# Pacing the indirect row gathers on the GpSimd queue by their landing semaphores

A Trainium2 kernel in raw Bass, reviewed for correctness before it was run.

## The reference

~~~python
import numpy as np
import jax
import jax.numpy as jnp
def _softmax(x, axis=-1):
    return jax.nn.softmax(x, axis=axis)
def _gelu(x):
    return jax.nn.gelu(x, approximate=True)
def _silu(x):
    return jax.nn.silu(x)
def _sigmoid(x):
    return jax.nn.sigmoid(x)
def _layernorm(x, axis=-1, eps=1e-05):
    m = jnp.mean(x, axis=axis, keepdims=True)
    v = jnp.var(x, axis=axis, keepdims=True)
    return (x - m) / jnp.sqrt(v + eps)
def _scatter_add(tgt, idx, src, axis=0):
    return tgt.at[idx].add(src)
def _segment_sum(src, seg, n):
    return jax.ops.segment_sum(src, seg, n)
kernel_name = 'mk_gnn_preln_d4_gnn_r8_4585ca'
def setup_inputs(seed: int=0):
    np.random.seed(seed)
    _w = jnp.asarray
    def _rec_inputs():
        import jax
        import jax.numpy as jnp
        _gk = jax.random.key(seed)
        x = -0.000202 + 1 * jax.random.normal(jax.random.fold_in(_gk, 1), (12500, 64), jnp.float32)
        _s = jax.random.randint(jax.random.fold_in(_gk, 2), (100000,), 0, 12500, jnp.int32)
        _d = jax.random.randint(jax.random.fold_in(_gk, 3), (100000,), 0, 12500, jnp.int32)
        _loop = jnp.arange(12500, dtype=jnp.int32)
        src = jnp.concatenate([_s, _d, _loop])
        dst = jnp.concatenate([_d, _s, _loop])
        _o = jnp.argsort(dst, stable=True)
        src = src[_o]
        dst = dst[_o]
        edge_attr_64 = -8.16379e-05 + 0.999858 * jax.random.normal(jax.random.fold_in(_gk, 12), (212500, 64), jnp.float32)
        return (x, src, dst, edge_attr_64)
    x, src, dst, edge_attr_64 = _rec_inputs()
    def _L0_gnn_setup():
        import jax, jax.numpy as jnp
        import numpy as np
        N_NODES = 12500
        N_EDGES = 200000
        D_FEAT = 64
        key = jax.random.key(seed)
        k1, k2, k3, k4 = jax.random.split(key, 4)
        features = jax.random.normal(k1, (N_NODES, D_FEAT), dtype=jnp.float32)
        W = jax.random.uniform(k2, (D_FEAT,), dtype=jnp.float32)
        src = jax.random.randint(k3, (N_EDGES,), 0, N_NODES, dtype=jnp.int32)
        dst = jax.random.randint(k4, (N_EDGES,), 0, N_NODES, dtype=jnp.int32)
        return {'features': features, 'W': W, 'src': src, 'dst': dst}
    _L0_gnn_all = _L0_gnn_setup()
    _L0_gnn_in = {k: v for k, v in _L0_gnn_all.items() if k in ('W',)}
    del _L0_gnn_all
    def _L1_gnn_setup():
        import jax, jax.numpy as jnp
        import numpy as np
        N_NODES = 12500
        N_EDGES = 200000
        IN_C, HID_C, OUT_C = (64, 128, 64)
        def _glorot(key, shape):
            fan_in, fan_out = (shape[1], shape[0])
            s = jnp.sqrt(6.0 / (fan_in + fan_out))
            return jax.random.uniform(key, shape, jnp.float32, -s, s)
        def _sage_conv(x, src, dst, W_l, b, W_r, n_nodes):
            msg = x[src]
            agg = jax.ops.segment_sum(msg, dst, num_segments=n_nodes)
            cnt = jax.ops.segment_sum(jnp.ones((src.shape[0],), x.dtype), dst, num_segments=n_nodes)
            agg = agg / jnp.maximum(cnt, 1.0)[:, None]
            return agg @ W_l.T + b + x @ W_r.T
        key = jax.random.key(seed)
        ks = jax.random.split(key, 8)
        x = jax.random.normal(ks[0], (N_NODES, IN_C), jnp.float32)
        edge_index = jax.random.randint(ks[1], (2, N_EDGES), 0, N_NODES, jnp.int64)
        return {'x': x, 'edge_index': edge_index, 'W1_l': _glorot(ks[2], (HID_C, IN_C)), 'b1': jnp.zeros((HID_C,), jnp.float32), 'W1_r': _glorot(ks[3], (HID_C, IN_C)), 'W2_l': _glorot(ks[4], (OUT_C, HID_C)), 'b2': jnp.zeros((OUT_C,), jnp.float32), 'W2_r': _glorot(ks[5], (OUT_C, HID_C))}
    _L1_gnn_all = _L1_gnn_setup()
    _L1_gnn_in = {k: v for k, v in _L1_gnn_all.items() if k in ('W1_l', 'b1', 'W1_r', 'W2_l', 'b2', 'W2_r')}
    del _L1_gnn_all
    def _L2_gnn_setup():
        import jax, jax.numpy as jnp
        import numpy as np
        N_NODES = 12500
        def _segment_softmax(e, dst, num_segments):
            m = jax.ops.segment_max(e, dst, num_segments=num_segments)
            m = jnp.where(jnp.isfinite(m), m, 0.0)
            ex = jnp.exp(e - m[dst])
            denom = jax.ops.segment_sum(ex, dst, num_segments=num_segments)
            return ex / denom[dst]
        key = jax.random.key(seed)
        ks = jax.random.split(key, 8)
        N, E, Din, Dout = (N_NODES, 200000, 64, 64)
        node_h = jax.random.normal(ks[0], (N, Din), jnp.float32)
        edge_h = jax.random.normal(ks[1], (E, Din), jnp.float32)
        src = jax.random.randint(ks[2], (E,), 0, N, dtype=jnp.int32)
        dst = jax.random.randint(ks[3], (E,), 0, N, dtype=jnp.int32)
        s = float(np.sqrt(2.0 / (Din + Dout)))
        W_fc = jax.random.normal(ks[4], (Dout, Din), jnp.float32) * s
        W_fcr = jax.random.normal(ks[5], (Dout, Din), jnp.float32) * s
        loop_W = jax.random.normal(ks[6], (Dout, Dout), jnp.float32) * s
        return {'node_h': node_h, 'edge_h': edge_h, 'src': src, 'dst': dst, 'W_fc': W_fc, 'W_fcr': W_fcr, 'loop_W': loop_W}
    _L2_gnn_all = _L2_gnn_setup()
    _L2_gnn_in = {k: v for k, v in _L2_gnn_all.items() if k in ('W_fc', 'W_fcr', 'loop_W')}
    del _L2_gnn_all
    def _L3_gnn_setup():
        import jax, jax.numpy as jnp
        import numpy as np
        N = 12500
        E = 125000
        IN_DIM = 64
        OUT_DIM = 64
        key = jax.random.key(seed)
        k1, k2, k3, k4 = jax.random.split(key, 4)
        x = jax.random.normal(k1, (N, IN_DIM), dtype=jnp.float32)
        edge_index = jax.random.randint(k2, (2, E), 0, N, dtype=jnp.int64)
        bound = 1.0 / np.sqrt(IN_DIM)
        W = jax.random.uniform(k3, (OUT_DIM, IN_DIM), dtype=jnp.float32, minval=-bound, maxval=bound)
        b = jax.random.uniform(k4, (OUT_DIM,), dtype=jnp.float32, minval=-bound, maxval=bound)
        return {'x': x, 'edge_index': edge_index, 'W': W, 'b': b}
    _L3_gnn_all = _L3_gnn_setup()
    _L3_gnn_in = {k: v for k, v in _L3_gnn_all.items() if k in ('W', 'b')}
    del _L3_gnn_all
    return {'x': x, 'src': src, 'dst': dst, 'edge_attr_64': edge_attr_64, 'L0_gnn_W': _L0_gnn_in['W'], 'L1_gnn_W1_l': _L1_gnn_in['W1_l'], 'L1_gnn_b1': _L1_gnn_in['b1'], 'L1_gnn_W1_r': _L1_gnn_in['W1_r'], 'L1_gnn_W2_l': _L1_gnn_in['W2_l'], 'L1_gnn_b2': _L1_gnn_in['b2'], 'L1_gnn_W2_r': _L1_gnn_in['W2_r'], 'L2_gnn_W_fc': _L2_gnn_in['W_fc'], 'L2_gnn_W_fcr': _L2_gnn_in['W_fcr'], 'L2_gnn_loop_W': _L2_gnn_in['loop_W'], 'L3_gnn_W': _L3_gnn_in['W'], 'L3_gnn_b': _L3_gnn_in['b']}
def reference(x, src, dst, edge_attr_64, L0_gnn_W, L1_gnn_W1_l, L1_gnn_b1, L1_gnn_W1_r, L1_gnn_W2_l, L1_gnn_b2, L1_gnn_W2_r, L2_gnn_W_fc, L2_gnn_W_fcr, L2_gnn_loop_W, L3_gnn_W, L3_gnn_b):
    import jax
    import jax.numpy as jnp
    def _L0_gnn_ref(features, W, src, dst):
        import jax, jax.numpy as jnp
        import numpy as np
        N_NODES = 12500
        N_EDGES = 200000
        D_FEAT = 64
        h = features * W
        msgs = jnp.take(h, src, axis=0)
        out = jax.ops.segment_sum(msgs, dst, num_segments=N_NODES)
        return out
    def _L1_gnn_ref(x, edge_index, W1_l, b1, W1_r, W2_l, b2, W2_r):
        import jax, jax.numpy as jnp
        import numpy as np
        N_NODES = 12500
        N_EDGES = 200000
        IN_C, HID_C, OUT_C = (64, 128, 64)
        def _glorot(key, shape):
            fan_in, fan_out = (shape[1], shape[0])
            s = jnp.sqrt(6.0 / (fan_in + fan_out))
            return jax.random.uniform(key, shape, jnp.float32, -s, s)
        def _sage_conv(x, src, dst, W_l, b, W_r, n_nodes):
            msg = x[src]
            agg = jax.ops.segment_sum(msg, dst, num_segments=n_nodes)
            cnt = jax.ops.segment_sum(jnp.ones((src.shape[0],), x.dtype), dst, num_segments=n_nodes)
            agg = agg / jnp.maximum(cnt, 1.0)[:, None]
            return agg @ W_l.T + b + x @ W_r.T
        src, dst = (edge_index[0], edge_index[1])
        n = x.shape[0]
        h = _sage_conv(x, src, dst, W1_l, b1, W1_r, n)
        h = jax.nn.relu(h)
        out = _sage_conv(h, src, dst, W2_l, b2, W2_r, n)
        return jnp.squeeze(out)
    def _L2_gnn_ref(node_h, edge_h, src, dst, W_fc, W_fcr, loop_W):
        import jax, jax.numpy as jnp
        import numpy as np
        N_NODES = 12500
        def _segment_softmax(e, dst, num_segments):
            m = jax.ops.segment_max(e, dst, num_segments=num_segments)
            m = jnp.where(jnp.isfinite(m), m, 0.0)
            ex = jnp.exp(e - m[dst])
            denom = jax.ops.segment_sum(ex, dst, num_segments=num_segments)
            return ex / denom[dst]
        N = node_h.shape[0]
        h = node_h @ W_fc.T
        eh = edge_h @ W_fcr.T
        alpha = _segment_softmax(eh, dst, N)
        z = h[src]
        agg = jax.ops.segment_sum(alpha * (z + eh), dst, num_segments=N)
        deg = jax.ops.segment_sum(jnp.ones((dst.shape[0],), h.dtype), dst, num_segments=N)
        h_new = jnp.where((deg > 0)[:, None], agg + h @ loop_W, h)
        return jax.nn.relu(h_new)
    def _L3_gnn_ref(x, edge_index, W, b):
        import jax, jax.numpy as jnp
        import numpy as np
        N = 12500
        E = 125000
        IN_DIM = 64
        OUT_DIM = 64
        i = edge_index[0]
        j = edge_index[1]
        msg = x[j] @ W.T + b
        n = x.shape[0]
        out = jax.ops.segment_sum(msg, i, num_segments=n)
        deg = jax.ops.segment_sum(jnp.ones((i.shape[0],), dtype=msg.dtype), i, num_segments=n)
        deg = jnp.maximum(deg, 1.0)[:, None]
        return out / deg
    edge_index = jnp.stack([src, dst])
    h = jnp.maximum(_layernorm(x, axis=-1), 0.0)
    x = x + _L0_gnn_ref(h, L0_gnn_W, src, dst)
    h = jnp.maximum(_layernorm(x, axis=-1), 0.0)
    x = x + _L1_gnn_ref(h, edge_index, L1_gnn_W1_l, L1_gnn_b1, L1_gnn_W1_r, L1_gnn_W2_l, L1_gnn_b2, L1_gnn_W2_r)
    h = jnp.maximum(_layernorm(x, axis=-1), 0.0)
    x = x + _L2_gnn_ref(h, edge_attr_64, src, dst, L2_gnn_W_fc, L2_gnn_W_fcr, L2_gnn_loop_W)
    h = jnp.maximum(_layernorm(x, axis=-1), 0.0)
    x = x + _L3_gnn_ref(h, edge_index, L3_gnn_W, L3_gnn_b)
    return x
_drawn_inputs = setup_inputs
def setup_inputs(seed=0):
    import zlib
    import numpy as np
    out = dict(_drawn_inputs(seed))
    spreads = {'L1_gnn_b1': (0.0, 0.373), 'L1_gnn_b2': (0.0, 0.322)}
    factors = {'L3_gnn_b': 3.337}
    for name, (base, spread) in spreads.items():
        noise = np.random.default_rng([zlib.crc32(name.encode()), seed]).standard_normal(out[name].shape)
        drawn = base * np.exp(spread * noise) if base else spread * noise
        out[name] = jnp.asarray(drawn.astype(out[name].dtype))
    for name, factor in factors.items():
        out[name] = (out[name] * factor).astype(out[name].dtype)
    return out
~~~

## The kernel before

This version passed the check below.

Parts that the change does not touch are left out, as marked.

~~~python
import numpy as np
import concourse.bass as bass
from concourse import mybir
from contextlib import ExitStack
P = 128
N, F, E, HID = 12500, 64, 212500, 128
T = -(-N // P)
CH = 4
GE = CH * P
G = -(-E // GE)
SLOTS = 8
UN = 2 * SLOTS
GI = G // UN
G2 = G // 2
HB = 1088
HL = T * HB
LEAD = HL - G2 * GE
F1, F3 = F + 1, 3 * F
XR = 4
OHB = 8
TAB = 8
AR = 99 * P
FB = 7
KS = 9
BIG = 3.0e38
assert G % (2 * UN) == 0 and T % 2 == 0 and T % FB == 0 and 0 < LEAD and HB == 8 * P + F
def gnn_kernel(nc, x, first_dst, dst_blk, dst_cols, src_cols, src_rows, ea2, w0, w1, b1, w2, b2, wfcr, wfc, wfc_t,
               loop_w, w3b, out):
    fp32, bf16, i32, u32 = mybir.dt.float32, mybir.dt.bfloat16, mybir.dt.int32, mybir.dt.uint32
    ALU = mybir.AluOpType
    ACT = mybir.ActivationFunctionType
    AX = mybir.AxisListType
    ds = bass.ds
    ctx = ExitStack()
    with ctx:
        def sb(name, shape, dt=fp32):
            return ctx.enter_context(nc.sbuf_tensor(name, shape, dt))
        def sem(name):
            return ctx.enter_context(nc.semaphore(name))
        def dram(name, shape, dt=fp32):
            return nc.dram_tensor(name, shape, dt, kind="Internal").ap()
        tables = [dram(f"table{i}", (T * P, F3), bf16) for i in range(3)] + [dram("table3", (T * P, F))]
        pm_d = dram("pm_d", (T, P, HB))
        gate_d = dram("gate_d", (2, HL + 64), bf16)
        ex_d = dram("ex_d", (2, HL, 2 * F))
        accs = [dram(f"acc{i}", (AR, F1)) for i in range(TAB)]
        xs = sb("xs", [P, T, F])
        hk = sb("hk", [P, T, F])
        dcol = sb("dcol", [P, G * CH])
        scol = sb("scol", [P, G * CH])
        idx = sb("idx", [P, G * CH], i32)
        prior = sb("prior", [P, G * CH])
        dinv = sb("dinv", [P, T])
        has = sb("has", [P, T])
        nhas = sb("nhas", [P, T])
        last = sb("last", [1, T + 1], i32)
        iota = sb("iota", [P, P])
        tpos = sb("tpos", [P, T])
        trisb = sb("trisb", [P, P])
        ident = sb("ident", [P, P])
        ones = sb("ones", [P, P])
        oneb = sb("oneb", [P, 2], bf16)
        zb = sb("zb", [P, 512], bf16)
        epsc = sb("epsc", [P, 1])
        spare = sb("spare", [P, 1])
        w0s = sb("w0s", [P, F])
        b2s = sb("b2s", [P, F])
        b1s = sb("b1s", [HID, 1])
        w1s = sb("w1s", [2 * F, HID])
        w2s = sb("w2s", [HID, 2 * F])
        wbd = sb("wbd", [P, P])
        wzu = sb("wzu", [F, 2 * F])
        wts = sb("wts", [F, F])
        lws = sb("lws", [F, F])
        w3s = sb("w3s", [F1, F])
        ringb = sb("ringb", [P, SLOTS * CH * F3], bf16)
        ring = ringb[:, :].rearrange("p (s k c) -> p s k c", s=SLOTS, k=CH)
        ring3 = ringb[:, :].bitcast(fp32)[:, 0:SLOTS * CH * F].rearrange("p (s k c) -> p s k c", s=SLOTS, k=CH)
        stage = sb("stage", [P, 2, SLOTS * CH], i32)
        ohs = sb("ohs", [P, OHB * GE], bf16)
        ohb = ohs[:, :].rearrange("p (s k e) -> p s k e", s=OHB, k=CH)
        ohf = ohs[:, :].bitcast(fp32)[:, 0:GE].rearrange("p (k e) -> p k e", k=CH)
        exr = sb("exr", [P, XR, CH, F3])
        big = sb("big", [P, 17408])
        def part(at, n):
            return big[:, at:at + n]
        ea = [part(h * HB, HB) for h in range(2)]
        pm = [part((2 + h) * HB, HB) for h in range(2)]
        gate = [part(4 * HB + h * (HB // 2), HB // 2).bitcast(bf16) for h in range(2)]
        mx, xe = part(5 * HB, HB), part(6 * HB, HB)
        exo = [part(7 * HB + h * 2 * KS * P, 2 * KS * P).rearrange("p (h m c) -> p h m c", h=2, m=2 * KS) for h in range(2)]
        h3 = part(0, T * F1).rearrange("p (t c) -> p t c", c=F1)
        at = T * F1
        pay = part(at, SLOTS * CH * F1).rearrange("p (s c) -> p s c", s=SLOTS)
        at += SLOTS * CH * F1
        same = part(at, 2 * GE).rearrange("p (s e) -> p s e", s=2)
        at += 2 * GE
        pick = part(at, GE)
        fin0 = T * F1
        fin = [part(fin0 + h * TAB * FB * F1, TAB * FB * F1) for h in range(2)]
        at = 7 * HB + 4 * KS * P
        srcb = part(at, XR * GE).bitcast(i32).rearrange("p (s e) -> p s e", s=XR)
        at += XR * GE
        junk = part(at, GE)
        at += GE
        to = part(at, G * CH)
        assert at + G * CH <= 17408
        h0 = part(0, T * F).rearrange("p (t c) -> p t c", c=F)
        tb0 = part(T * F, T * F3 // 2).bitcast(bf16).rearrange("p (t c) -> p t c", c=F3)
        dst_i = ringb[:, :].bitcast(i32)[:, 0:G * CH]
        dst_b = exr[:, :, :, :].rearrange("p s k c -> p (s k c)")[0:T, 0:2 * (HB + 2)].bitcast(i32).rearrange(
            "p (h e) -> p h e", h=2)
        gate_b = sb("gate_b", [T, 2, HB + 2], bf16)
        GP = G // 4
        g0i, g0f, thr = sb("g0i", [GP, 4], i32), sb("g0f", [GP, 4]), sb("thr", [P, T])
        below = sb("below", [GP, 4, T])
        idx4 = prior[:, :].bitcast(i32)
        carry = sb("carry", [P, 1])
        fac = sb("fac", [P, FB])
        aT = [sb(f"aT{h}", [F1, P]) for h in range(2)]
        dsum = sb("dsum", [P, FB * F1])
        st6 = sb("st6", [P, 6])
        mv = sb("mv", [P, 2])
        sd = sb("sd", [P, 1])
        rs = sb("rs", [P, 1])
        yc = sb("yc", [P, F])
        catw = sb("catw", [P, 2 * F])
        hT = sb("hT", [P, P])
        hidT = sb("hidT", [P, P])
        hrow = sb("hrow", [P, F])
        tr = [sb(f"tr{h}", [P, F3], bf16) for h in range(2)]
        trow = [sb(f"trow{h}", [P, F]) for h in range(2)]
        tmp = [sb(f"tmp{i}", [P, F]) for i in range(4)]
        pair = ctx.enter_context(nc.psum_tensor("pair", [P, 2 * 512], fp32))
        bank = [pair[:, 0:512], pair[:, 512:1024]]
        fixed = ctx.enter_context(nc.psum_tensor("fixed", [P, 512], fp32))
        iotat = [fixed[:, h * P:(h + 1) * P] for h in range(2)]
        tri = fixed[:, 2 * P:3 * P]
        wide = ctx.enter_context(nc.psum_tensor("wide", [P, 3 * 512], fp32))
        flip = [ctx.enter_context(nc.psum_tensor(f"flip{i}", [P, 512], fp32))[:, :] for i in range(2)]
        eh = wide[:, 0:HB]
        pick_ps = wide[:, 0:512]
        fcols = [(0, 512), (512, 512), (1024, HB - 1024)]
        s_const, s_settled, s_in, s_prep = sem("s_const"), sem("s_settled"), sem("s_in"), sem("s_prep")
        s_sq, s_cnt, s_last = sem("s_sq"), sem("s_cnt"), sem("s_last")
        s_tab0 = sem("s_tab0")
        s_tab = [None] + [[sem(f"s_tab{p}_{h}") for h in range(2)] for p in (1, 2, 3)]
        s_din, s_gate, s_zero, s_wz = sem("s_din"), sem("s_gate"), sem("s_zero"), sem("s_wz")
        s_carry = sem("s_carry")
        landed = [sem(f"landed{i}") for i in range(SLOTS)]
        staged = [sem(f"staged{i}") for i in range(2)]
        exl = [sem(f"exl{i}") for i in range(XR)]
        srl = [sem(f"srl{i}") for i in range(XR)]
        def sems(p, names):
            return {n: sem(f"{n}_{p}") for n in names.split()}
        common = "rows_ready slots_free oh_ready oh_free sums_ready sums_used step "
        q = [sems(0, common + "mvar root h_done"),
             sems(1, common + "catT hT_rdy hid hid_rdy lin lin_used u_done"),
             sems(2, common + "mvar root hTp hT_rdy zz zz_used z_done dup pidx"),
             sems(3, common + "mvar root ex_free h_done"),
             sems(4, "oh_ready oh_free same_rdy src_rdy pick_rdy rows_done pay_rdy pay_free stage_free iota_rdy")]
        f_ld = [sem(f"f_ld{h}") for h in range(2)]
        f_mm, f_scan = sem("f_mm"), sem("f_scan")
        f_st = [sem(f"f_st{h}") for h in range(2)]
        b_ld = [sem(f"b_ld{h}") for h in range(2)]
        b_mm, b_scan, b_carry, b_sub, b_ex, b_xe, b_tp, b_cp = [
            sem(n) for n in "b_mm b_scan b_carry b_sub b_ex b_xe b_tp b_cp".split()]
        b_st = [sem(f"b_st{h}") for h in range(2)]
        s_acc = [sem(f"s_acc{h}") for h in range(2)]
        s_ld8 = [sem(f"s_ld8{h}") for h in range(2)]
        z_sum, z_tp, z_cp, z_mm, z_out, z_fac = [sem(n) for n in "z_sum z_tp z_cp z_mm z_out z_fac".split()]
        s_out = sem("s_out")
        NIN = 15
        NB = 5
        N0, N1, N2, N3 = 11, 7, 8, 11
        def settle(eng):
            eng.sem_inc(s_settled, 1)
        def tile_range(eng, t):
            settle(eng)
            a = eng.value_load(last[0:1, ds(t, 1)], min_val=0, max_val=G - 1)
            b = eng.value_load(last[0:1, ds(t + 1, 1)], min_val=0, max_val=G - 1)
            return a, b
        def visits(eng, t, visit):
            a, b = tile_range(eng, t)
            visit(a, a + t, False)
            with eng.If(a < b):
                with eng.Fori(a, b) as g:
                    visit(g + 1, g + t + 1, True)
        marks = {}
        ctx.enter_context(nc.allow_non_contiguous_dma(reason="a few hundred single elements"))
        block = ctx.enter_context(nc.Block())
        @block.gpsimd
        def _(pool):
            pool.memset(ident[:, :], 0.0).then_inc(s_const, 1)
            pool.memset(trisb[:, :], 1.0).then_inc(s_const, 1)
            pool.memset(ones[:, :], 1.0).then_inc(s_const, 1)
            pool.memset(oneb[:, :], 1.0).then_inc(s_const, 1)
            pool.memset(prior[:, :], 0.0).then_inc(s_const, 1)
            pool.memset(epsc[:, :], 1e-5).then_inc(s_const, 1)
            pool.memset(zb[:, :], 0.0).then_inc(s_const, 1)
            pool.memset(wbd[:, :], 0.0).then_inc(s_const, 1)
            pool.iota(iota[:, :], pattern=[[1, P]], base=0, channel_multiplier=0,
                      allow_small_or_imprecise_dtypes=True).then_inc(s_const, 1)
            pool.iota(tpos[:, :], pattern=[[P, T]], base=0, channel_multiplier=0,
                      allow_small_or_imprecise_dtypes=True).then_inc(s_const, 1)
            pool.iota(thr[:, :], pattern=[[P, T]], base=P, channel_multiplier=0,
                      allow_small_or_imprecise_dtypes=True).then_inc(s_const, 1)
            pool.iota(spare[:, :], pattern=[[0, 1]], base=N, channel_multiplier=1,
                      allow_small_or_imprecise_dtypes=True).then_inc(s_const, 1)
            pool.wait_ge(s_const, 12)
            pool.affine_select(out=ident[:, :], in_=ident[:, :], compare_op=ALU.not_equal, fill=1.0, base=0,
                               pattern=[[-1, P]], channel_multiplier=1).then_inc(s_const, 1)
            pool.affine_select(out=trisb[:, :], in_=trisb[:, :], compare_op=ALU.is_gt, fill=0.0, base=0,
                               pattern=[[-1, P]], channel_multiplier=1).then_inc(s_const, 1)
            for p in range(4):
                s = q[p]
                pool.sem_inc(s["slots_free"], SLOTS)
                if p == 0:
                    pool.wait_ge(s_tab0, 16)
                else:
                    for h in range(2):
                        pool.wait_ge(s_tab[p][h], 16 * (T // 2))
                with pool.Fori(0, GI) as i:
                    for u in range(UN):
                        st, slot = divmod(u, SLOTS)
                        if slot == 0:
                            pool.wait_ge(staged[st], i * 16 + 16 * (GI * p + 1))
                        pool.wait_ge(s["slots_free"], i * UN + u + 1)
                        settle(pool)
                        for k in range(CH):
                            c = slot * CH + k
                            to_row = ring3[:, slot, k, :] if p == 3 else ring[:, slot, k, :]
                            pool.indirect_dma_start(
                                out=to_row, out_offset=None, in_=tables[p],
                                in_offset=bass.IndirectOffsetOnAxis(ap=stage[:, st, c:c + 1].bitcast(u32), axis=0),
                            ).then_inc(landed[slot], 16)
            s = q[4]
            pool.wait_ge(s_zero, 16 * TAB)
            with pool.Fori(0, GI) as i:
                for u in range(UN):
                    st, slot = divmod(u, SLOTS)
                    if slot == 0:
                        pool.wait_ge(staged[st], i * 16 + 16 * (GI * 4 + 1))
                    pool.wait_ge(s_acc[u % 2], i * (CH * 16 * SLOTS) + CH * 16 * (u // 2))
                    pool.sem_inc(s["pay_free"], 1)
                    if slot == 1:
                        pool.sem_inc(s["stage_free"], 1)
                    pool.wait_ge(s["pay_rdy"], i * UN + u + 1)
                    settle(pool)
                    for k in range(CH):
                        c = slot * CH + k
                        pool.indirect_dma_start(
                            out=accs[CH * (u % 2) + k],
                            out_offset=bass.IndirectOffsetOnAxis(ap=stage[:, st, c:c + 1].bitcast(u32), axis=0),
                            in_=pay[:, slot, k * F1:(k + 1) * F1], in_offset=None, compute_op=ALU.add,
                        ).then_inc(s_acc[u % 2], 16)
        @block.sync
        def _(sp):
            sp.dma_start(xs[:, :, :], x).then_inc(s_in, 16)
            sp.dma_start(idx[:, :], src_cols).then_inc(s_in, 16)
            sp.dma_start(g0i[:, :], first_dst).then_inc(s_in, 16)
            sp.dma_start(w0s[:, :], w0.partition_broadcast(P)).then_inc(s_in, 16)
            sp.dma_start(b2s[:, :], b2.partition_broadcast(P)).then_inc(s_in, 16)
            sp.dma_start(b1s[:, :], b1).then_inc(s_in, 16)
            sp.dma_start(dst_i, dst_cols).then_inc(s_in, 16)
            for dst, src in ((w1s, w1), (w2s, w2), (wts, wfc), (lws, loop_w), (w3s, w3b)):
                sp.dma_start(dst[:, :], src).then_inc(s_in, 16)
            sp.dma_start(wzu[:, 0:F], wfc_t).then_inc(s_in, 16)
            sp.wait_ge(s_const, 12)
            sp.dma_start(wbd[0:F, 0:F], wfcr).then_inc(s_in, 16)
            sp.dma_start(wbd[F:P, F:P], wfcr).then_inc(s_in, 16)
            for a in accs:
                sp.dma_start(a.rearrange("(p b c) f -> p b (c f)", b=9, c=11),
                             prior[:, 0:11 * F1].unsqueeze(1).to_broadcast([P, 9, 11 * F1])).then_inc(s_zero, 16)
            def load_stage(st, g0, of):
                settle(sp)
                sp.dma_start(stage[:, st, :], of[:, ds(g0 * CH, SLOTS * CH)]).then_inc(staged[st], 16)
            def load_ex(slot, half, g):
                row = g * GE + LEAD if half == 0 else g * -GE + (LEAD + (G - 1) * GE)
                settle(sp)
                sp.dma_start(exr[:, slot, :, 0:2 * F],
                             ex_d[half, ds(row, GE), :].rearrange("(p k) c -> p k c", k=CH)).then_inc(exl[slot], 16)
            def load_src(slot, g):
                settle(sp)
                sp.dma_start(srcb[:, slot, :], src_rows[ds(g * GE, GE)].partition_broadcast(P)).then_inc(srl[slot], 16)
            sp.wait_ge(s_in, 16 * NIN)
            load_stage(0, 0, idx)
            load_stage(1, SLOTS, idx)
            for p in range(3):
                s = q[p]
                if p == 2:
                    for h in range(2):
                        sp.wait_ge(b_st[h], 16 * 4 * (T // 2))
                    sp.sem_inc(s["dup"], 2 * CH)
                    load_src(0, 0)
                    load_src(1, 1)
                def step(i, u, final):
                    slot = u % SLOTS
                    sp.wait_ge(landed[slot], i * (2 * CH * 16) + CH * 16 * (2 * GI * p + u // SLOTS + 1))
                    if p == 2:
                        settle(sp)
                        sp.wait_ge(srl[u % XR], i * (16 * UN // XR) + 16 * (u // XR + 1))
                    sp.sem_inc(s["rows_ready"], 1)
                    if slot == SLOTS - 1:
                        load_stage(u // SLOTS, (u - slot) if final else (i + 1) * UN + (u - slot), idx)
                    if p == 2 and not (final and u >= UN - 2):
                        sp.wait_ge(s["dup"], i * UN * CH + CH * u + CH)
                        load_src((u + 2) % XR, i * UN + u + 2)
                with sp.Fori(0, GI - 1) as i:
                    for u in range(UN):
                        step(i, u, False)
                for u in range(UN):
                    step(GI - 1, u, True)
            s = q[3]
            sp.sem_inc(s["ex_free"], 2)
            load_ex(0, 0, 0)
            load_ex(1, 0, 1)
            def step3(i, u, half, edge):
                slot = u % SLOTS
                sp.wait_ge(landed[slot], i * (2 * CH * 16) + CH * 16 * (2 * GI * 3 + u // SLOTS + 1))
                settle(sp)
                sp.wait_ge(exl[u % XR], i * (16 * UN // XR) + 16 * (u // XR + 1))
                sp.sem_inc(s["rows_ready"], 1)
                if slot == SLOTS - 1 and not (edge and half == 1):
                    load_stage(u // SLOTS, (i + 1) * UN + (u - slot), idx)
                ahead = edge and u >= UN - 2
                if not (ahead and half == 1):
                    sp.wait_ge(s["ex_free"], i * UN + u + 1)
                    load_ex((u + 2) % XR, 1 if ahead else half, i * UN + u + 2)
            for half in range(2):
                with sp.Fori(half * GI // 2, (half + 1) * GI // 2 - 1) as i:
                    for u in range(UN):
                        step3(i, u, half, False)
                for u in range(UN):
                    step3((half + 1) * GI // 2 - 1, u, half, True)
            s = q[4]
            sp.wait_ge(q[2]["pidx"], 5)
            load_stage(0, 0, idx4)
            sp.sem_inc(s["same_rdy"], 2 * CH)
            load_src(0, 0)
            load_src(1, 1)
            def step4(i, u, final):
                sp.wait_ge(srl[u % XR], i * (16 * UN // XR) + 16 * (G // XR + u // XR + 1))
                sp.sem_inc(s["src_rdy"], 1)
                if u == 4:
                    sp.wait_ge(s["stage_free"], i * 2 + 1)
                    load_stage(1, i * UN + SLOTS, idx4)
                if u == 12 and not final:
                    sp.wait_ge(s["stage_free"], i * 2 + 2)
                    load_stage(0, i * UN + UN, idx4)
                if not (final and u >= UN - 2):
                    sp.wait_ge(s["same_rdy"], i * UN * CH + CH * u + CH)
                    load_src((u + 2) % XR, i * UN + u + 2)
            with sp.Fori(0, GI - 1) as i:
                for u in range(UN):
                    step4(i, u, False)
            for u in range(UN):
                step4(GI - 1, u, True)
            for h in range(2):
                sp.wait_ge(s_acc[h], CH * 16 * G // 2)
            with sp.Fori(0, T // FB // 2) as i:
                for h in range(2):
                    sp.wait_ge(z_sum, i * 2 + (h + 1))
                    settle(sp)
                    for k in range(TAB):
                        sp.dma_start(fin[h][:, k * FB * F1:(k + 1) * FB * F1].rearrange("p (t c) -> p t c", c=F1),
                                     accs[k][ds((i * 2 + h) * (FB * P), FB * P), :].rearrange("(t p) c -> p t c", p=P)
                                     ).then_inc(s_ld8[h], 16)
            sp.wait_ge(s_out, 16 * (T // FB))
        @block.vector
        def _(dve):
            steps = [0]
            def link(ins):
                steps[0] += 1
                ins.then_inc(s_prep, 1)
                dve.wait_ge(s_prep, steps[0])
                return steps[0]
            V = nc.vector
            dve.wait_ge(s_const, 14)
            dve.wait_ge(s_in, 16 * NIN)
            def over(col):
                return col[:, :].unsqueeze(2).to_broadcast([P, T, F])
            xc = hk[:, :, :]
            link(V.tensor_reduce(has[:, :], xs[:, :, :], AX.X, ALU.add))
            link(V.tensor_scalar(has[:, :], has[:, :], 1.0 / F, None, ALU.mult))
            link(V.tensor_tensor(xc, xs[:, :, :], over(has), ALU.subtract))
            link(V.tensor_tensor(h0, xc, xc, ALU.mult))
            marks["var"] = link(V.tensor_reduce(dinv[:, :], h0, AX.X, ALU.add))
            link(V.tensor_copy(scol[:, :], idx[:, :]))
            link(V.tensor_copy(dcol[:, :], dst_i))
            link(V.tensor_copy(tri, trisb[:, :]))
            link(V.tensor_copy(g0f[:, :], g0i[:, :]))
            for a in range(4):
                marks["below"] = link(V.tensor_scalar(below[:, a, :], thr[0:GP, :], g0f[:, a:a + 1], None, ALU.is_gt))
            dve.wait_ge(s_sq, 1)
            link(V.reciprocal(dinv[:, :], nhas[:, :]))
            link(V.tensor_tensor(xc, xc, over(dinv), ALU.mult))
            link(V.scalar_tensor_tensor(h0, xc, 0.0, w0s[:, :].unsqueeze(1).to_broadcast([P, T, F]), ALU.max, ALU.mult))
            link(V.tensor_copy(tb0[:, :, 0:F], h0))
            link(V.tensor_tensor(h0, h0, tb0[:, :, 0:F], ALU.subtract))
            link(V.tensor_copy(tb0[:, :, F:2 * F], h0))
            marks["tab"] = link(V.tensor_tensor(tb0[:, :, 2 * F:F3], h0, tb0[:, :, F:2 * F], ALU.subtract))
            dve.wait_ge(s_cnt, 1)
            link(V.memset(last[0:1, 0:1], 0))
            link(V.tensor_scalar(last[0:1, 1:T + 1], wide[0:1, 0:T], 1.0, -1.0, ALU.max, ALU.add))
            dve.sem_inc(s_last, 1)
            dve.wait_ge(s_din, 16)
            link(V.tensor_tensor(gate_b[:, :, 0:HB + 1], dst_b[:, :, 1:HB + 2], dst_b[:, :, 0:HB + 1], ALU.is_equal))
            marks["gate"] = link(V.tensor_scalar(gate_b[:, :, 0:HB + 1], gate_b[:, :, 0:HB + 1], -1.0, BIG, ALU.add, ALU.mult))
            dve.wait_ge(s_wz, 1)
            marks["end"] = link(V.tensor_copy(wzu[:, F:2 * F], flip[0][0:F, 0:F]))
            dve.wait_ge(s_tab0, 16)
            link(V.memset(pm[1], 0.0))
            def tile_iota(t, h):
                settle(dve)
                return V.tensor_scalar(iotat[h], iota[:, :], tpos[:, ds(t, 1)], None, ALU.add)
            def build(s, g, v, h):
                dve.wait_ge(s["oh_free"], v + 1)
                V.tensor_tensor(ohb[:, ds(v % OHB, 1), :, :].rearrange("p o k e -> p (o k) e"),
                                iotat[h].unsqueeze(1).to_broadcast([P, CH, P]),
                                dcol[:, ds(g * CH, CH)].unsqueeze(2).to_broadcast([P, CH, P]),
                                ALU.is_equal).then_inc(s["oh_ready"], 1)
            def build_f(s, g, v, h):
                for k in range(CH):
                    dve.wait_ge(s["oh_free"], v * CH + (k + 1))
                    V.tensor_tensor(ohf[:, k, :], iotat[h], dcol[:, ds(g * CH + k, 1)].to_broadcast([P, P]),
                                    ALU.is_equal).then_inc(s["oh_ready"], 1)
            def row(tile, t, a=0, b=F):
                return tile[:, ds(t, 1), a:b].rearrange("p o c -> p (o c)")
            def three(terms):
                return terms.rearrange("p (a c) -> p c a", a=3)
            s = q[0]
            with dve.Fori(0, T // 2) as i:
                for h in range(2):
                    t = i * 2 + h
                    def chain(n, ins):
                        ins.then_inc(s["step"], 1)
# ... lines 438 to 651 left out
        def _(act):
            S = nc.scalar
# ... lines 654 to 792 left out
        def _(pe):
            M = nc.tensor.matmul
# ... lines 795 to 938 left out
def kernel(**inputs):
# ... lines 940 to 981 left out
    for name, v in arrays.items():
        arrays[name] = np.ascontiguousarray(v)
        args[name] = nc.dram_tensor(f"in_{name}", v.shape, mybir.dt.from_np(v.dtype), kind="ExternalInput").ap()
    out = nc.dram_tensor("out", (P, T, F), mybir.dt.float32, kind="ExternalOutput").ap()
# ... lines 986 to 989 left out
~~~

## The change

The change paces the gathers that feed the eight-slot row ring. After issuing the four indirect DMAs of a slot, GpSimd waits on that slot's `landed` semaphore until it is within one DMA's increment of the slot's full count, then moves to the next slot. This bounds how many gather descriptors are outstanding while leaving a little overlap at the tail. The consumer's full-count wait and the slot hand-back stay as they were.

~~~diff
--- before.py
+++ after.py
@@ -233,8 +233,9 @@
                             pool.indirect_dma_start(
                                 out=to_row, out_offset=None, in_=tables[p],
                                 in_offset=bass.IndirectOffsetOnAxis(ap=stage[:, st, c:c + 1].bitcast(u32), axis=0),
                             ).then_inc(landed[slot], 16)
+                        pool.wait_ge(landed[slot], i * (2 * CH * 16) + CH * 16 * (2 * GI * p + st + 1) - 16)
             s = q[4]
             pool.wait_ge(s_zero, 16 * TAB)
             with pool.Fori(0, GI) as i:
                 for u in range(UN):
~~~

## The check

The check is the build for the chip, then a run in the instruction-level simulator with its race detector on. The run must end, and the outputs must be finite and agree with the reference within bounds. The ways it can end:

A. it passes
B. a data race: two accesses to the same memory (SBUF, PSUM or DRAM) that nothing orders, a PSUM bank conflict among them
C. a semaphore race: a wait that different increments can meet, or an increment or clear that is not ordered with a wait and can change what the wait sees
D. deadlock or hang: instructions wait on each other for ever, whether the build finds the cycle, the simulator stops, or the run times out
E. NaN or inf turns up in an output or on the way
F. wrong values: finite, but they differ from the reference by more than the check allows
G. a read of memory that was never written or still holds another tile's data, or an access out of bounds
H. the build refuses the kernel: no space, an operand or instruction that the hardware rules do not allow, or a check of the builder such as low-precision accumulation
I. the chip stops the program with an error

## The review, before the run

**What the new wait counts.** The constants give G = 416, UN = 16 and GI = 26. Each slot is filled twice per trip with CH = 4 DMAs of 16, so `landed[slot]` rises by 64 per fill, 128 per trip and 3328 per pass.
- p=0, i=0, u=0 waits for 48 of 64.
- u=8 (slot 0, st=1) waits for 112 of 128.
- i=1, u=0 waits for 176 of 192.
- p=1, i=0, u=0 waits for 3376 of 3392.
- The last fill of pass 3 waits for 13296 of 13312.

The formula tracks the right fill on every trip. The target is always the full count less 16.

**Who increments it.** All four increments come from `.then_inc(landed[slot], 16)` in the `for k in range(CH)` loop. Nothing waits between these DMAs, so all four are in flight on one semaphore when the new line runs. Earlier fills of the slot are settled. `pool.wait_ge(s["slots_free"], i * UN + u + 1)` needs the consumer, and the consumer needs `rows_ready`. SP raises `rows_ready` only after its own full-count wait on `landed[slot]`.

**Least trusted place: the `- 16`.** A threshold of 48 above the fill's base does not identify a set of DMAs. Any three of the four can meet it. If the increments arrive singly, so can a mix of parts of all four.

The Trainium skill ("DMA: Bandwidth & Descriptors") says that only the full count means the data landed, and that DMAs sharing a queue are not ordered in their completion. Issue order therefore does not make the first three the ones that satisfy the wait. The remaining increment is also unordered with the wait, and may come before or after it.

The rest of the shown code avoids this shape:
- SP waits for `CH * 16 * (2 * GI * p + u // SLOTS + 1)`, which is every increment issued so far.
- `s_acc` is split by `u % 2`, and each wait asks for everything issued on that half.
- `staged`, `exl` and `srl` have one semaphore per slot.
- `s_in` is awaited at all 15 × 16.

The new line is the only shown wait on a partial count with several DMAs outstanding. A detector that checks semaphores should object on the first fill, even though no data depends on the wait.

**Data in the ring.** The wait publishes nothing. `rows_ready` still follows SP's full wait, so consumers never read a slot after three of four gathers. No SBUF race is added.

**Stage buffer.** `stage[:, st, :]` is reloaded after slot 7's `landed` reaches its full count, with slots 0 to 6 already awaited in order by SP. This is unchanged.

**Deadlock.** The gathers were issued before the wait and need no other engine to finish. SP and the consumer do not depend on GpSimd passing the new line to finish the current fill. No cycle appears, and the threshold is below what will arrive.

**Semaphore range and reset.** Values stay under 13313, the same range SP already uses. `landed` is never cleared, so the thresholds only rise.

**Build.** `st`, `slot`, `p` and `i` are all in scope at the new indentation, and the expression has the form of SP's wait. Back-to-back waits before `settle(pool)` exist already, as with `staged` followed by `slots_free`. At u=8 there are now three in a row, which should be legal.

**Scatter pass (`q[4]`).** The added line is inside the `for p in range(4)` loop only, so the accumulate pass is untouched.

**Numerics, shapes and uninitialised reads.** No operand, table or index changes. The extra wait only delays later gathers.

Chances: A 0.13, B 0.03, C 0.78, D 0.02, E 0.005, F 0.01, G 0.01, H 0.01, I 0.005.

Forecast: C

## The result

The version failed with a semaphore race.

~~~text
SemaphoreRace: Pool (I-103) waits for semaphore $119 landed0 >= 48, which can be met by Pool (I-87) (incremented it to 16), Pool (I-90) (incremented it to 32), Pool (I-93) (incremented it to 48) and also by Pool (I-90) (incremented it to 32), Pool (I-93) (incremented it to 48), Pool (I-96) (incremented it to 64): on hardware the wait may pass after either.
~~~

## The repair

A later version passed the same check. Against the failing version:

~~~diff
--- before.py
+++ after.py
@@ -228,19 +228,20 @@
                         pool.wait_ge(s["slots_free"], i * UN + u + 1)
                         settle(pool)
                         for k in range(CH):
                             c = slot * CH + k
                             to_row = ring3[:, slot, k, :] if p == 3 else ring[:, slot, k, :]
                             pool.indirect_dma_start(
                                 out=to_row, out_offset=None, in_=tables[p],
                                 in_offset=bass.IndirectOffsetOnAxis(ap=stage[:, st, c:c + 1].bitcast(u32), axis=0),
                             ).then_inc(landed[slot], 16)
-                        pool.wait_ge(landed[slot], i * (2 * CH * 16) + CH * 16 * (2 * GI * p + st + 1) - 16)
+                        if u % 2:
+                            pool.wait_ge(landed[slot], i * (2 * CH * 16) + CH * 16 * (2 * GI * p + st + 1))
             s = q[4]
             pool.wait_ge(s_zero, 16 * TAB)
             with pool.Fori(0, GI) as i:
                 for u in range(UN):
                     st, slot = divmod(u, SLOTS)
                     if slot == 0:
                         pool.wait_ge(staged[st], i * 16 + 16 * (GI * 4 + 1))
                     pool.wait_ge(s_acc[u % 2], i * (CH * 16 * SLOTS) + CH * 16 * (u // 2))
                     pool.sem_inc(s["pay_free"], 1)
~~~

## Why

The failing line is the one added after the four gathers of a slot:

`pool.wait_ge(landed[slot], i * (2 * CH * 16) + CH * 16 * (2 * GI * p + st + 1) - 16)`

Just above it, `for k in range(CH)` issues four indirect DMAs, each with `.then_inc(landed[slot], 16)`. No wait stands between them, so all four can be in flight on one semaphore when the line runs. The fill raises the semaphore by 64, and the threshold stops 16 short of that.

The message is this arithmetic on slot 0. With p = 0, i = 0 and st = 0 the threshold is 64 − 16 = 48, which matches `landed0 >= 48`. The next fill of slot 0, at u = 8, would ask for 112. The message therefore belongs to the first fill.

The message lists four increments, I-87, I-90, I-93 and I-96, which took the semaphore to 16, 32, 48 and 64. Those are the four gathers of that fill. Any three of them give 48. The tool prints two such sets: the first three, and the last three.

Issue order does not choose between the sets, because DMAs on one queue may complete out of order. The wait therefore has no definite set of producers, which is what "on hardware the wait may pass after either" says. The same shape recurs at every fill of every slot. The printed message names only this wait.

In the repair, dropping `- 16` removes the fault. The threshold becomes 64 above the fill's base, which only all four increments reach.

The threshold is then also the sum of every increment that the shown code has issued on that semaphore by this point, earlier fills included. One set of increments can then meet the wait, so this is a cure and not a silenced check.

The line `if u % 2:` has no part in the cure. It makes Pool wait only on odd slots. The even slots' gathers count on other semaphores, so this wait's count does not include their increments. It looks like pacing, giving back overlap that a full wait after every slot would cost. The full-count wait without that condition was not run, but by the same count it should have no race either.

The version with no wait here at all passed the check. The line is thus not needed for correctness, and deleting it is the other repair that a run supports.

The evidence does not settle what the pacing does to speed. It also does not show whether the failing version's outputs would have been right: no values are reported from that run.

## On a chip

On a chip the wait would pass after an unpredictable part of the four gathers, since the Trainium skill ("DMA: Bandwidth & Descriptors") says an intermediate semaphore value does not tell which bytes have landed. In the code shown nothing is read on the strength of this wait: SP still waits for the full count before `rows_ready`, and the version without the wait passed, so the likely effect is loose pacing and not wrong data. This rests on the skill page and the shown code; the consumers' own lines are left out, and no chip run is shown.

## The review in hindsight

The review forecast C and named the line. The deciding step was counting the increments in flight against the threshold: "A threshold of 48 above the fill's base does not identify a set of DMAs. Any three of the four can meet it." It also argued that the base is settled, by following `slots_free` back through the consumer to SP's full wait. That covers the fills that need a consumer's release. The first eight fills of each pass are let through by Pool's own `pool.sem_inc(s["slots_free"], SLOTS)`, and in passes 1 to 3 the point rests on the `s_tab[p]` waits, whose increments are in lines left out. The tool reported the first fill, as predicted, where the base is zero.

It kept the semaphore question apart from the data question. Finding that "The wait publishes nothing" closed the data-race letter without closing this one.

No other flaw shows. Its remark that increments may arrive singly was not needed: the tool's message counts whole steps of 16, and these already give two sets.

## What to carry to other kernels

When a wait is added on a semaphore that several DMAs in flight share, compare its threshold with the sum of all increments that may have been issued by the time it passes. If it is smaller than that sum, and above what is already known to have arrived, more than one set of increments may meet it and the wait names no particular transfer. Issue order on one queue does not help, because completion is not ordered. The race detector refused this wait even though it served only as pacing. Wait for the full count, and if waits are thinned out to keep overlap, check what still bounds and orders the transfers left unwaited.
